# A change to a kernel

A Trainium2 kernel in raw Bass. Each change is traced through the code before it is run; then its result is given, and at the end why.

## The inputs

From the reference program:

~~~python
kernel_name = 'mk_gnn_preln_d4_gnn_r16_a83d61'
~~~

The reference program's inputs, by name, type and shape:

~~~text
x: float32 [3125, 128]
src: int32 [50000]
dst: int32 [50000]
edge_weight: float32 [50000]
L0_gnn_W0: float32 [128, 64]
L0_gnn_b0: float32 [64]
L0_gnn_W1: float32 [128, 64]
L0_gnn_b1: float32 [64]
L0_gnn_fc0: float32 [64, 1]
L0_gnn_bf0: float32 [1]
L0_gnn_fc1: float32 [64, 1]
L0_gnn_bf1: float32 [1]
L1_gnn_W_lin: float32 [128, 128]
L1_gnn_b_lin: float32 [128]
L1_gnn_W_att: float32 [256, 4]
L1_gnn_b_att: float32 [4]
L2_gnn_Wq1: float32 [128, 512]
L2_gnn_bq1: float32 [512]
L2_gnn_Wk1: float32 [128, 512]
L2_gnn_bk1: float32 [512]
L2_gnn_Wv1: float32 [128, 512]
L2_gnn_bv1: float32 [512]
L2_gnn_Ws1: float32 [128, 512]
L2_gnn_bs1: float32 [512]
L2_gnn_Wq2: float32 [512, 256]
L2_gnn_bq2: float32 [256]
L2_gnn_Wk2: float32 [512, 256]
L2_gnn_bk2: float32 [256]
L2_gnn_Wv2: float32 [512, 256]
L2_gnn_bv2: float32 [256]
L2_gnn_Ws2: float32 [512, 128]
L2_gnn_bs2: float32 [128]
L3_gnn_ln_gamma: float32 [128]
L3_gnn_ln_beta: float32 [128]
L3_gnn_W: float32 [128, 256]
L3_gnn_b: float32 [128]
~~~

## The kernel

This version passes the check below. Parts that the changes do not touch are left out, as marked.

~~~python
import concourse.bass as bass
from concourse import mybir
from contextlib import ExitStack
class Steps:
    def __init__(self, eng, sem, i, per, first=0):
        self.eng, self.sem, self.start, self.per, self.n = eng, sem, i * per + first, per, 0
    def did(self, ins):
        self.n += 1
        ins.then_inc(self.sem, 1)
    def link(self, ins):
        self.did(ins)
        self.eng.wait_ge(self.sem, self.start + self.n)
    def end(self):
        assert self.n == self.per, (self.n, self.per)
def gnn_stack(nc, a, out):
    f32, bf16, i32 = mybir.dt.float32, mybir.dt.bfloat16, mybir.dt.int32
    ALU, ACT, AX = mybir.AluOpType, mybir.ActivationFunctionType, mybir.AxisListType.X
    ds = bass.ds
    x_in, src_in, dst_in, w_in = a["x"], a["src"], a["dst"], a["edge_weight"]
    P, F = 128, 128
    N, E = x_in.shape[0], src_in.shape[0]
    NB = -(-N // P)
    NFULL = N // P
    NREST = N - NFULL * P
    NP = NB * P
# ... lines 26 to 29 left out
    S4 = 4
    U = S4 * HU
    G = -(-(E // P + NB) // U)
    T = G * U
    TQ = T // 4
    TP = T + 1 + (P * J - E) // P
    CB = 5
    CH = NB // CB
    CN = CB * P
    BIG = float(2.0 ** 120)
    NG = J // HU
# ... lines 41 to 44 left out
    with ctx:
# ... lines 46 to 54 left out
        relT_dram = [dram("relT_by_src", [T, P], bf16), dram("relT_by_dst", [T, P], bf16)]
# ... lines 56 to 61 left out
        t_k2 = dram("t_k2", [NP, 256])
        t_v2 = dram("t_v2", [NP, 256])
        t_h3 = dram("t_h3", [NP, F])
        x = sb("x_nodes", [P, NB, F])
        acc = sb("acc", [P, NB, 512])
        big = sb("big", [P, NB, 512])
        h2T = sb("h2T", [P, NP])
# ... lines 69 to 77 left out
        def view(base, at, shape, dt=f32):
            n = 1
            for s in shape:
                n *= s
            words = n if dt in (f32, i32) else n // 2
            v = base[:, at:at + words]
            if dt != f32:
                v = v.bitcast(dt)
            if len(shape) == 2:
                v = v.rearrange("p (a b) -> p a b", a=shape[0])
            if len(shape) == 3:
                v = v.rearrange("p (a b c) -> p a b c", a=shape[0], b=shape[1])
            return v
        def carve(at, shape, dt=f32):
            return view(work, at, shape, dt)
        accf = acc[:, :, :].rearrange("p a b -> p (a b)")
        bigf = big[:, :, :].rearrange("p a b -> p (a b)")
# ... lines 95 to 104 left out
        relB = carve(10240, [2, HU * P], bf16)
# ... lines 106 to 122 left out
        earlier = carve(7296, [2, HU * P], bf16)
# ... lines 124 to 188 left out
        hT = carve(1920, [CN])
# ... lines 190 to 192 left out
        ps = ctx.enter_context(nc.psum_tensor("ps", [P, 8, 512], f32))
        psf = ps[:, :, :].rearrange("p a b -> p (a b)")
        psum_blocks = psf[:, 0:NP].rearrange("p (b f) -> p b f", f=P)
# ... lines 196 to 200 left out
        rest = view(accf, 12000, [NB, 4])
        pE = sb("pE", [P, 2, HU, 4])
        zE = sb("zE", [P, 2, HU, 4])
        aS = sb("aS", [P, 2 * HU, 4])
        xl = bigf[:, 0:NP].rearrange("p (b f) -> p b f", f=F)
        q2 = bigf[:, 0:2 * NP].rearrange("p (b f) -> p b f", f=256)
        s2 = bigf[:, 2 * NP:3 * NP].rearrange("p (b f) -> p b f", f=F)
# ... lines 208 to 216 stand in the diff
        bv_part = carve(6528, [512], bf16)
        wlin = h2T[:, 384:512]
        watt = sb("watt", [P, 8])
        blinT = sb("blinT", [P, 1])
        battb = sb("battb", [P, 4])
        wq1 = sb("wq1", [P, 512])
        wk1 = h2T[:, 928:1440]
# ... lines 224 to 227 left out
        bs1T = sb("bs1T", [P, 4])
        bv4 = view(h2T, 2688, [4, 128])[0:12]
        bv12 = sb("bv12", [12, 4, 128], bf16)
        third = sb("third", [12, 4])
        w3 = h2T[:, 1440:1696]
# ... lines 233 to 238 stand in the diff
        w01 = h2T[:, 0:128]
        brow = h2T[:, 128:384].rearrange("p (a b) -> p a b", a=2)
        bf_b = sb("bf_b", [P, 2])
        s_cst = sem("constants_ready")
        s_x = sem("x_loaded")
# ... lines 244 to 251 left out
        s_gate = sem("pool_gate")
# ... lines 253 to 258 left out
        s_relB = [sem("rel_rows0"), sem("rel_rows1")]
        s_dloB = [sem("dlo_rows0"), sem("dlo_rows1")]
        s_gath = [sem(f"gathered{k}") for k in range(S4)]
        s_out = sem("out_written")
        s_wt = sem("weights_loaded")
        s_wT = sem("weights_transposed")
        s_wTe = sem("weights_transposed_copied")
        NWT = 38
        block = ctx.enter_context(nc.Block())
        NLN = 9
# ... lines 269 to 278 stand in the diff
            return t[ds(i * CN, CN), :].rearrange("(b p) f -> p b f", p=P)
        made = {}
        def ph(name):
            if name not in made:
                made[name] = sem(name)
            return made[name]
        rounds = {n: r for r, n in enumerate(("L0h1", "L0h2", "L1C", "L2A", "L2C", "L2D", "L2F", "L3"))}
        rel_rounds = {n: r for r, n in enumerate(("L1", "L1C", "L2A", "L2D"))}
        EARLIER = {"L0h2": 1, "L3": 2, "L2D": 1}
        SHARED = {"L0h1": "sum", "L0h2": "sum", "L3": "sum", "L2A": "dot", "L2D": "dot"}
        RING = {"L0h2": 0, "L1C": 1, "L2A": 2, "L2C": 3, "L2D": 4, "L2F": 5}
        CLOSED = {"L0h1": 1, "L0h2": 2, "L1C": 3, "L2F": 4, "L3": 5}
        KEPT = {"L0h1": 1, "L1C": 2, "L2C": 3}
        SCORED = {"L1": 1, "L2A": 2, "L2D": 3}
        TURNED = {"n0": 0, "n1": CH + 1, "n2": 2 * (CH + 1), "n3": 3 * (CH + 1), "n4": 4 * (CH + 1)}
# ... lines 294 to 301 stand in the diff
            return i * S4 + h
        def nth(name, i, h):
            return EARLIER.get(name, 0) * G * S4 + half_no(i, h)
        def sig(name, what):
            return ph(SHARED.get(name, name) + what)
# ... lines 307 to 309 left out
        def gathered(name, i):
            return (rounds[name] * G + i + 1) * HU * 16
        def rel_count(name, i, h):
            return (rel_rounds[name] * G * 2 + i * 2 + h // 2 + 1) * 16
        def loaded_blocks(engine, o, i, h):
            return [b for c in (0, QU) for b in nc.values_load_multi_w_load_instructions(
                blk[o][0:1, ds(i * U + h * HU + c, QU)], engines=[engine], min_val=0, max_val=NB - 1,
                skip_runtime_bounds_check_because="the sort counts block ends and takes the minimum with NB - 1")[1]]
        def tiles_of(i, h):
            return ds(i * U + h * HU, HU)
        def each_half(eng, half):
            with eng.Fori(0, G) as i:
                for h in range(S4):
                    half(i, h)
# ... lines 324 to 336 left out
        def _(sp):
# ... lines 338 to 346 left out
            def key_rows(o):
                sp.wait_ge(ph("keyT_written"), 16 * o + 16)
                with sp.Fori(0, NG // 2) as i:
                    for s in (0, 1):
                        sp.wait_ge(ph("key_rows_used"), o * NG + i * 2 + s + 1)
                        at = ds(i * 2 * HU + s * HU, HU)
                        sp.dma_start(loB[:, s, :], loT_dram[o][at, :].rearrange("t e -> (t e)").partition_broadcast(P)).then_inc(s_rowsB[s], 16)
# ... lines 354 to 359 left out
            for n, nm in enumerate(("b0", "b1", "fc0", "fc1")):
                v = a["L0_gnn_" + nm]
                v = v if n < 2 else v.rearrange("a b -> (a b)")
                sp.dma_start(brow[:, n // 2, (n % 2) * 64:(n % 2) * 64 + 64], v.partition_broadcast(P)).then_inc(s_w0, 16)
            for n in (0, 1):
                sp.dma_start(bf_b[:, n:n + 1], a[f"L0_gnn_bf{n}"].partition_broadcast(P)).then_inc(s_w0, 16)
# ... lines 366 to 384 left out
            with sp.Fori(0, CH) as i:
                sp.wait_ge(ph("n0_evac"), i + 2)
                sp.dma_start(table_rows(t_v0, i), vs).then_inc(ph("n0_table"), 16)
                sp.wait_ge(ph("n0_table"), i * 16 + 16)
                sp.sem_inc(ph("node_stored"), 1)
# ... lines 390 to 395 left out
            def rel_rows_out(o):
                sp.wait_ge(s_rele, 2 if o == 0 else 3)
                sp.dma_start(relT_dram[o].rearrange("(q r) e -> r q e", q=4), relTs[0:TQ, :, :]).then_inc(s_relw, 16)
                if o == 0:
                    sp.dma_start(dloT_dram.rearrange("(q r) e -> r q e", q=4), dloTs[0:TQ, :, :]).then_inc(s_relw, 16)
            def rel_rows(name, o):
                used = ph("rel_used")
                if name == "L1":
                    sp.sem_inc(used, 2)
                with sp.Fori(0, G) as i:
                    for h in range(S4):
                        sp.wait_ge(used, rel_rounds[name] * G * S4 + half_no(i, h) + 1)
                        rows_h = relT_dram[o][tiles_of(i, h), :].rearrange("t e -> (t e)")
                        sp.dma_start(relB[:, h % 2, :], rows_h.partition_broadcast(P)).then_inc(s_relB[h % 2], 16)
                        if name == "L1":
                            dlo_h = dloT_dram[tiles_of(i, h), :].rearrange("t e -> (t e)")
                            sp.dma_start(dloB[:, h % 2, :], dlo_h.partition_broadcast(P)).then_inc(s_dloB[h % 2], 16)
            def node_table(name, table, tile):
                with sp.Fori(0, CH) as i:
                    sp.wait_ge(ph("node_filled"), FILLED[name] + i + 1)
                    sp.dma_start(table_rows(table, i), tile).then_inc(ph(name + "_table"), 16)
                    sp.wait_ge(ph(name + "_table"), i * 16 + 16)
                    sp.sem_inc(ph("node_stored"), 1)
# ... lines 419 to 421 left out
            sp.dma_start(t_v1.rearrange("(b p) f -> p b f", p=P), acc[:, :, 64:129]).then_inc(ph("v1_table"), 16)
# ... lines 423 to 425 left out
            rel_rows("L1", 0)
# ... lines 427 to 433 left out
            rel_rows("L1C", 1)
            sp.wait_ge(ph("kept"), KEPT["L1C"])
            for i in range(CH):
                sp.wait_ge(ph("node_filled"), FILLED["n2"] + i + 1)
                sp.dma_start(table_rows(t_h2, i), hs2[i % 2]).then_inc(ph("n2_table"), 16)
                sp.wait_ge(ph("n2_table"), i * 16 + 16)
                sp.sem_inc(ph("node_stored"), 1)
# ... lines 441 to 458 stand in the diff
            sp.dma_start(out[NFULL * P:N, :], x[0:NREST, NFULL, :]).then_inc(s_out, 16)
            sp.wait_ge(s_out, 32)
        @block.gpsimd
        def _(pool):
            nc.gpsimd.memset(ident[:, :], 0.0).then_inc(s_cst, 1)
# ... lines 464 to 475 left out
            def gate(s, n):
                pool.wait_ge(s, n)
                pool.sem_inc(s_gate, 1)
            def scatter(o):
                def slots(i, h, free):
                    if free:
                        pool.wait_ge(s_sc[h], (o * (NG // NS) + i) * HU * 16)
                        pool.sem_inc(s_gate, 1)
                    pool.wait_ge(ph("rows_ready"), o * NG + i * NS + h + 1)
                    pool.sem_inc(s_gate, 1)
                    j = i * NS * HU + h * HU
                    at = slice(h * HU, (h + 1) * HU)
                    nc.gpsimd.tensor_copy(sc_idx[:, at], rowI[o][:, ds(j, HU)]).then_inc(s_cp, 1)
                    nc.gpsimd.tensor_copy(sc_rec[o][:, at, :], recE[o][:, ds(j, HU), :]).then_inc(s_cp, 1)
# ... lines 490 to 512 left out
            def gathers(name, o, table, width, landing):
                r = rounds[name]
                if name in RING and RING[name] == 0:
                    pool.sem_inc(ph("ring_free"), S4)
                def slots(i, h, again):
                    if again:
                        pool.wait_ge(s_gath[h], (r * G + i) * HU * 16)
                        pool.sem_inc(s_gate, 1)
                    nc.gpsimd.tensor_copy(idx_slot[:, h * HU:(h + 1) * HU],
                                          rec[o][:, tiles_of(i, h), 0].bitcast(i32)).then_inc(ph("indices"), 1)
# ... lines 523 to 540 left out
                with pool.Fori(1, G - 1) as i:
                    for h in range(S4):
                        half(i, h, (i, h + 1) if h < S4 - 1 else (i + 1, 0), True)
                for h in range(S4):
                    half(G - 1, h, (G - 1, h + 1) if h < S4 - 1 else None, True)
            gate(s_filled, 32)
            scatter(0)
            gate(s_rec, 16)
            gate(ph("n0_table"), CH * 16)
            gate(ph("rows_ready"), 2 * NG)
            gathers("L0h1", 0, t_v0, 128, ring)
            gate(ph("v1_table"), 16)
            gathers("L0h2", 0, t_v1, 65, ring)
            scatter(1)
            gate(ph("pos_written"), 16)
# ... lines 556 to 558 left out
                    bass.IndirectOffsetOnAxis(ap=node_pos[:, b:b + 1], axis=0)).then_inc(ph("node_values"), 16)
            gate(ph("xl_table"), 32)
            gathers("L1C", 1, t_xl, 140, ring140)
            gate(ph("n2_table"), 16 * CH)
            gate(ph("stage_free"), FREE["n2"])
# ... lines 564 to 573 stand in the diff
            gathers("L3", 1, t_h3, F, ring)
        @block.vector
        def _(dve):
            V = nc.vector
            flow = Steps(dve, ph("flow"), 0, 0)
            link = flow.link
            def bc(v, n):
                return v.unsqueeze(len(v.shape)).to_broadcast(list(v.shape) + [n])
            link(V.memset(kI, NP))
            link(V.memset(oI, NP))
# ... lines 584 to 641 left out
            def rows_of_edges(o):
# ... lines 643 to 653 left out
                def mask(i, s):
                    g = o * NG + i * 2 + s
                    dve.wait_ge(ph("compared"), g + 1)
                    V.tensor_tensor(earlier[:, s, :].rearrange("p (k e) -> p k e", e=P), psf[:, s * 1024:s * 1024 + HU * P].rearrange("p (k e) -> p k e", e=P),
                                    lower.unsqueeze(1).to_broadcast([P, HU, P]), ALU.mult).then_inc(ph("masked"), 1)
                def then(i, s):
# ... lines 660 to 674 left out
                    V.scalar_tensor_tensor(rowI[o][:, ds(i * 2 * HU + s * HU, HU)], low_, float(TP), high_, ALU.mult, ALU.add).then_inc(ph("rows_ready"), 1)
# ... lines 676 to 708 left out
            def sweep_one_hots(name, o, weighted):
                def half(i, h):
                    dve.wait_ge(sig(name, "_product"), nth(name, i, h) + 1)
                    s = h % 2
                    at = slice(s * HU, (s + 1) * HU)
                    if weighted:
                        one_hots(ohm[:, at, :], o, i, h).then_inc(sig(name, "_plain"), 1)
                        dve.wait_ge(sig(name, "_plain"), nth(name, i, h) + 1)
                        w = rec[o][:, tiles_of(i, h), 2:3].to_broadcast([P, HU, P])
                        V.tensor_tensor(oh[:, at, :], ohm[:, at, :], w, ALU.mult).then_inc(sig(name, "_onehot"), 1)
                    else:
                        one_hots(oh[:, at, :], o, i, h).then_inc(sig(name, "_onehot"), 1)
# ... lines 721 to 733 left out
            with dve.Fori(0, CH) as i:
                s = Steps(dve, ph("node_dve"), i, NLN, DONE["n0"])
                dve.wait_ge(ph("node_turned"), TURNED["n0"] + i + 1)
                layer_norm(s, x[:, ds(i * CB, CB), :], lambda: dve.wait_ge(ph("node_root"), ROOTS["n0"] + i + 1))
# ... lines 738 to 748 left out
            dve.wait_ge(ph("n0_table"), 16 * CH)
# ... lines 750 to 797 left out
            with dve.Fori(0, CH) as i:
                s = Steps(dve, ph("node_dve"), i, N1, DONE["n1"])
                dve.wait_ge(ph("node_turned"), TURNED["n1"] + i + 1)
                layer_norm(s, x[:, ds(i * CB, CB), :], lambda: dve.wait_ge(ph("node_root"), ROOTS["n1"] + i + 1))
                s.link(V.tensor_scalar(hs, hs, 0.0, None, ALU.max))
                dve.wait_ge(ph("node_mm"), MM["n1"] + i + 1)
# ... lines 804 to 806 left out
                pa = psf[:, 3072:3072 + CB * 8].rearrange("p (b f) -> p b f", f=8)
# ... lines 808 to 824 left out
            def scores_first(i, h):
# ... lines 826 to 830 left out
                dve.wait_ge(ph("L1_onehot"), half_no(i, h) + 1)
                dve.sem_inc(ph("rel_used"), 1)
                hi = ohhi1[:, s, :].rearrange("p (k b) -> p k b", b=26)[:, :, 0:NB]
                V.tensor_tensor(hi, bc(dhiF[:, tiles_of(i, h)], NB),
                                bval[:, 0:NB].unsqueeze(1).to_broadcast([P, HU, NB]), ALU.is_equal).then_inc(ph("L1_high"), 1)
# ... lines 836 to 927 left out
            def looked_up(name, i, h):
                v = looked[:, h % 2, :].rearrange("p (k f) -> p k f", f=4)
                dve.wait_ge(sig(name, "_looked"), half_no(i, h) + 3)
                V.tensor_reduce(v, ps[:, 7, 0:HU * 12].rearrange("p (k c f) -> p k f c", c=3, f=4), AX,
                                ALU.add).then_inc(ph(name + "_read"), 1)
                dve.wait_ge(ph(name + "_read"), half_no(i, h) + 2)
                return v
            def messages_first(i, h):
                s = h % 2
                dve.wait_ge(ph("L1C_looked"), half_no(i, h) + 1)
                rel_one_hots("L1C", i, h, ohTb[:, s, :]).then_inc(ph("rel_used"), 1)
                dve.wait_ge(ph("L1C_product"), half_no(i, h) + 1)
                one_hots(oh[:, s * HU:(s + 1) * HU, :], 1, i, h).then_inc(ph("L1C_onehot"), 1)
            def messages(i, h):
# ... lines 942 to 950 left out
                dve.wait_ge(ph("L1C_exp"), half_no(i, h) + 1)
# ... lines 952 to 965 left out
            dve.sem_inc(ph("node_stored"), 1)
            def norm_n2(i):
                s = Steps(dve, ph("node_dve"), i, N2, DONE["n2"])
                if i >= 2:
                    dve.wait_ge(ph("node_turned"), TURNED["n2"] + i)
                    dve.wait_ge(ph("node_stored"), STORED["n2"] + i)
                layer_norm(s, x[:, i * CB:(i + 1) * CB, :], lambda: dve.wait_ge(ph("node_root"), ROOTS["n2"] + i + 1), hs2[i % 2])
                s.link(V.tensor_scalar(hs2[i % 2], hs2[i % 2], 0.0, None, ALU.max))
                dve.sem_inc(ph("node_filled"), 1)
                s.end()
            def keep_n2(i):
# ... lines 977 to 980 left out
                V.tensor_tensor(node1[:, i * CB:(i + 1) * CB, 0:4], ps[:, 7, 0:CB * 4].rearrange("p (b f) -> p b f", f=4),
                                qk_rows[:, :, F].unsqueeze(1).to_broadcast([P, CB, 4]), ALU.add).then_inc(ph("n2_evac"), 1)
# ... lines 983 to 987 left out
            dve.wait_ge(ph("n2_evac"), CH * (CB + 1))
            link(V.tensor_copy(rest, node1[:, :, 0:4]))
            split(link, [node12[:, :, c, :] for c in range(3)], rest)
            dve.sem_inc(ph("stage_free"), 1)
            def scores_l2a(i, h, nxt):
# ... lines 993 to 1016 left out
                V.tensor_tensor(alpha[:, tiles_of(i, h), :], aS[:, sl, :], pl, ALU.add).then_inc(sig("L2A", "_scored"), 1)
            def one_hots_l2a(i, h):
                s = h % 2
                dve.wait_ge(sig("L2A", "_looked"), half_no(i, h) + 1)
                rel_one_hots("L2A", i, h, ohTq[:, s, :])
                rel_one_hots("L2A", i, h, ohT[:, s, :]).then_inc(ph("rel_used"), 1)
            def with_next(eng, half):
                with eng.Fori(0, G - 1) as i:
                    for h in range(S4):
                        half(i, h, (i, h + 1) if h < S4 - 1 else (i + 1, 0))
                for h in range(S4):
                    half(G - 1, h, (G - 1, h + 1) if h < S4 - 1 else None)
            one_hots_l2a(0, 0)
            with_next(dve, scores_l2a)
            dve.wait_ge(sig("L2A", "_scored"), G * S4 + 2)
# ... lines 1032 to 1043 left out
            def values_l2c(i, h, nxt):
                s = h % 2
                m = half_no(i, h)
                blocks = loaded_blocks(mybir.EngineType.DVE, 1, i, h)
                def add(k):
                    dve.wait_ge(ph("L2C_product"), m * HU + k + 1 + 4)
                    part = acc[:, ds(blocks[k], 1), :]
                    V.tensor_tensor(part, part, ps[:, k % 4, :].unsqueeze(1), ALU.add).then_inc(ph("L2C_added"), 1)
# ... lines 1052 to 1061 left out
                    dve.wait_ge(ph("L2C_added"), m * HU + k + 4)
                    add(k)
            link(V.tensor_scalar(flags, bc(deg[1][:, :], 12), 0.0, None, ALU.is_gt))
            dve.sem_inc(ph("flags_ready"), 1)
            weighted_one_hots(0, 0)
# ... lines 1067 to 1092 stand in the diff
            def scores_l2d(i, h, nxt):
                s = h % 2
                m = nth("L2D", i, h)
                sl = slice(s * HU, (s + 1) * HU)
                def total(k):
                    dve.wait_ge(sig("L2D", "_multiplied"), m * HU + k + 5)
                    V.tensor_reduce(aS[:, s * HU + k, 0:2], ps[:, k % 4, 0:2 * P].rearrange("p (h c) -> p h c", h=2), AX,
                                    ALU.add).then_inc(sig("L2D", "_reduced"), 1)
                dve.wait_ge(s_gath[h], gathered("L2D", i))
                for k in range(HU):
                    dve.wait_ge(sig("L2D", "_q"), m * HU + k + 1)
                    q = ps[:, k % 4, 0:2 * P]
                    V.tensor_tensor(q, q, ring256[:, h * HU + k, :], ALU.mult).then_inc(sig("L2D", "_multiplied"), 1)
                    if k > 0:
                        total(k - 1)
                    if k == 3 and nxt:
                        one_hots_l2d(*nxt)
                total(HU - 1)
                dve.sem_inc(ph("ring_free"), 1)
# ... lines 1112 to 1118 stand in the diff
            dve.wait_ge(ph("sm_back"), 6)
            link(V.memset(zero_b, 0.0))
            dve.sem_inc(ph("sums_zero"), 1)
            def mix(i, h):
                s = h % 2
                m = half_no(i, h)
                dve.wait_ge(ph("L2F_product"), m + 1)
                one_hots(ohv[:, s * HU:(s + 1) * HU, :], 1, i, h).then_inc(ph("L2F_onehot"), 1)
                V.tensor_copy(relw[:, s, :, 1:3], alpha[:, tiles_of(i, h), 0:2]).then_inc(ph("L2F_weights"), 1)
# ... lines 1128 to 1135 left out
            each_half(dve, mix)
            dve.wait_ge(ph("closed"), CLOSED["L2F"])
            link(V.tensor_tensor(x[:, :, :], x[:, :, :], psum_blocks, ALU.add))
            link(V.tensor_tensor(x[:, :, :], x[:, :, :], s2, ALU.add))
# ... lines 1140 to 1145 left out
            dve.sem_inc(ph("node_stored"), 1)
            with dve.Fori(0, CH) as i:
                s = Steps(dve, ph("node_dve"), i, N3, DONE["n3"])
                part = ds(i * CB, CB)
                dve.wait_ge(ph("node_turned"), TURNED["n3"] + i + 1)
                dve.wait_ge(ph("node_stored"), STORED["n3"] + i + 1)
                layer_norm(s, x[:, part, :], lambda: dve.wait_ge(ph("node_root"), ROOTS["n3"] + i * 2 + 1))
                s.link(V.tensor_scalar(hs, hs, 0.0, None, ALU.max))
                layer_norm(s, hs, lambda: dve.wait_ge(ph("node_root"), ROOTS["n3"] + i * 2 + 2))
# ... lines 1155 to 1157 left out
                dve.sem_inc(ph("node_filled"), 1)
                s.link(V.tensor_tensor(x[:, part, :], x[:, part, :], rows3[:, 2:3, :].to_broadcast([P, CB, F]), ALU.add))
                dve.wait_ge(ph("node_mm"), MM["n3"] + i + 1)
# ... lines 1161 to 1164 left out
            dve.sem_inc(ph("stage_free"), 1)
# ... lines 1166 to 1170 left out
            with dve.Fori(0, CH) as i:
                s = Steps(dve, ph("node_dve"), i, 2, DONE["n4"])
                part = ds(i * CB, CB)
                dve.wait_ge(ph("node_turned"), TURNED["n4"] + i + 1)
                s.link(V.tensor_tensor(hs, acc[:, part, 0:F], bc(sums[:, part, 3], F), ALU.mult))
                dve.wait_ge(ph("node_mm"), MM["n4"] + i + 1)
# ... lines 1177 to 1181 left out
        def _(act):
            A = nc.scalar
            act.sem_inc(ph("counts_kept"), 2)
            def keep_counts(o):
                act.wait_ge(ph("keyT_turned"), o + 1)
                A.activation(loTs[0:JQ, :, :].rearrange("p q e -> p (q e)"), ps[0:JQ, 7, :], ACT.Copy).then_inc(ph("keyT_copied"), 1)
                with act.Fori(0, NG // 2) as i:
                    for s in (0, 1):
                        act.wait_ge(ph("counted"), o * NG + i * 2 + s + 3)
                        A.activation(counts[:, :, ds(i * 2 * HU + s * HU, HU)],
                                     ps[:, 4 + s, 0:HU * NB].rearrange("p (k b) -> p b k", b=NB), ACT.Copy).then_inc(ph("counts_kept"), 1)
            def high_bases(o):
                act.wait_ge(ph("bases"), o + 1)
                with act.Fori(0, NG // 2) as i:
                    for s in (0, 1):
                        act.wait_ge(ph("found"), o * NG + i * 2 + s + 1)
                        A.activation(base_hi[:, s, :].rearrange("p (k b) -> p k b", b=NB), bases_of(i, s),
                                     ACT.Copy).then_inc(ph("base_high"), 1)
# ... lines 1200 to 1202 left out
            act.sem_inc(ph("node_stored"), 1)
            with act.Fori(0, CH) as i:
                act.wait_ge(ph("node_dve"), DONE["n0"] + i * NLN + VAR)
                A.activation(st[:, 32:32 + CB], st[:, 24:24 + CB], ACT.Sqrt).then_inc(ph("node_root"), 1)
                act.wait_ge(ph("node_turned"), TURNED["n0"] + i + 2)
                act.wait_ge(ph("node_mm"), MM["n0"] + i + 1)
                A.activation(hT, psf[:, 0:CN], ACT.Copy).then_inc(ph("node_hT"), 1)
                act.wait_ge(ph("node_mm"), MM["n0"] + i + 2)
                act.wait_ge(ph("node_stored"), STORED["n0"] + i + 1)
                A.activation(vs.rearrange("p b f -> p (b f)"), psf[:, 1024:1024 + CN], ACT.Copy).then_inc(ph("n0_evac"), 1)
# ... lines 1213 to 1216 left out
            A.activation(relTs[0:TQ, :, :].rearrange("p q e -> p (q e)"), ps[0:TQ, 7, :], ACT.Copy).then_inc(s_rele, 1)
            act.wait_ge(s_relp, 2)
            A.activation(dloTs[0:TQ, :, :].rearrange("p q e -> p (q e)"), ps[0:TQ, 6, :], ACT.Copy).then_inc(s_rele, 1)
            act.wait_ge(s_w0, 128)
            for hop in (0, 1):
                act.wait_ge(ph("l0e_sum"), hop + 1)
                A.activation(l0_small[:, 4, 0:NB], l0_small[:, 3, 0:NB], ACT.Sigmoid,
                             bias=bf_b[:, hop:hop + 1]).then_inc(ph("l0e_gate"), 1)
# ... lines 1225 to 1229 left out
            A.activation(w3T[:, :, :].rearrange("p a b -> p (a b)"), ps[:, 5, 0:256], ACT.Copy).then_inc(s_wTe, 1)
# ... lines 1231 to 1237 left out
            A.activation(qk_rows[:, 3, :], ps[:, 6, 129:258], ACT.Copy).then_inc(s_wTe, 1)
            act.sem_inc(ph("n1_xlT"), 1)
            with act.Fori(0, CH) as i:
                act.wait_ge(ph("node_dve"), DONE["n1"] + i * (NLN + 3) + VAR)
                A.activation(st[:, 32:32 + CB], st[:, 24:24 + CB], ACT.Sqrt).then_inc(ph("node_root"), 1)
                act.wait_ge(ph("node_turned"), TURNED["n1"] + i + 2)
                act.wait_ge(ph("n1_xlT"), i + 1)
                A.activation(hT, psf[:, 0:CN], ACT.Copy).then_inc(ph("node_hT"), 1)
                act.wait_ge(ph("n1_xlT"), i + 2)
                A.activation(xlT, psf[:, 2048:2048 + CN], ACT.Identity, bias=blinT[:, 0:1]).then_inc(ph("n1_xlTe"), 1)
            def softmax(n, H, show, factor=1.0):
                act.wait_ge(ph("sm_keys_turned"), n + 1)
                A.activation(keyR[0:TQ, :], ps[0:TQ, 4, :], ACT.Copy).then_inc(ph("sm_keys_copied"), 1)
                act.wait_ge(ph("sm_ends_turned"), n + 1)
                A.activation(rows[0:H, 0, 0:TQ], ps[0:H, 5, 0:TQ], ACT.Copy)
                A.activation(rows[0:H, 1, 0:TQ], ps[0:H, 5, P:P + TQ], ACT.Copy).then_inc(ph("sm_ends_copied"), 1)
# ... lines 1254 to 1256 left out
                if not show:
                    for h in range(H):
                        act.wait_ge(ph("sm_returned"), (0, 0, 4)[n] + h + 1)
                        A.activation(alpha[:, :, h].rearrange("p (r q) -> p q r", q=4),
                                     ps[:, h, 0:T].rearrange("p (q r) -> p q r", q=4), ACT.Copy, scale=factor).then_inc(ph("sm_back"), 1)
# ... lines 1262 to 1264 left out
            A.activation(relTs[0:TQ, :, :].rearrange("p q e -> p (q e)"), ps[0:TQ, 7, :], ACT.Copy).then_inc(s_rele, 1)
            def exp_l1c(i, h):
                act.wait_ge(ph("L1C_dve"), half_no(i, h) * 5 + 3)
                A.activation(pE[:, h % 2, :, 0:4], zE[:, h % 2, :, :], ACT.Exp).then_inc(ph("L1C_exp"), 1)
            each_half(act, exp_l1c)
            for i in range(CH):
                act.wait_ge(ph("node_dve"), DONE["n2"] + i * N2 + VAR)
                A.activation(st[:, 32:32 + CB], st[:, 24:24 + CB], ACT.Sqrt).then_inc(ph("node_root"), 1)
                act.wait_ge(ph("node_turned"), TURNED["n2"] + i + 2)
                A.activation(h2T[:, i * CN:(i + 1) * CN], psf[:, 0:CN], ACT.Copy).then_inc(ph("node_hT"), 1)
            def sum_heads(i, h):
# ... lines 1276 to 1278 left out
                for k in range(HU):
                    act.wait_ge(sig("L2A", "_multiplied"), m * HU + k + 5)
                    for hd in (2, 3):
                        q = prod[:, k % 4, hd * P:(hd + 1) * P]
                        ins = A.activation(q, q, ACT.Copy, accum_out=aS[:, s * HU + k, hd:hd + 1])
                    ins.then_inc(ph("L2A_summed"), 1)
            act.sem_inc(sig("L2A", "_scored"), 2)
            each_half(act, sum_heads)
            softmax(1, 4, False)
            def weigh_heads(i, h):
                s = h % 2
                m = half_no(i, h)
                act.wait_ge(ph("L2C_weights"), m * 2 + 2)
                act.wait_ge(ph("L2C_plain"), m + 1)
                for k in range(HU):
                    act.wait_ge(ph("L2C_product"), m * HU + k + 1)
                    for hd in range(1, 4):
                        ins = A.activation(ohw[:, k % 4, hd * P:(hd + 1) * P], ohm[:, s * HU + k, :], ACT.Copy,
                                           scale=relw[:, s, k, 1 + hd:2 + hd])
                    ins.then_inc(ph("L2C_scaled"), 1)
            each_half(act, weigh_heads)
            def keep_flags(i):
                act.wait_ge(ph("n2b_fl"), i + 1)
                A.activation(flT[0:12, i % 2, :], psf[0:12, 1024:1024 + CN], ACT.Copy).then_inc(ph("n2b_flT"), 1)
            act.wait_ge(ph("kept"), KEPT["L2C"])
            keep_flags(0)
            for i in range(CH):
# ... lines 1306 to 1314 stand in the diff
                m = half_no(i, h)
                act.wait_ge(ph("L2F_weights"), m + 1)
                act.wait_ge(s_gath[h], gathered("L2F", i))
                for k in range(HU):
                    act.wait_ge(ph("L2F_taken"), m * HU + k + 1)
                    A.activation(mixed[:, k % 4, :], ring256[:, h * HU + k, 0:F], ACT.Copy,
                                 scale=relw[:, s, k, 1:2]).then_inc(ph("L2F_scaled"), 1)
            each_half(act, scale_l2f)
# ... lines 1323 to 1325 left out
            with act.Fori(0, CH) as i:
                for n in (0, 1):
                    act.wait_ge(ph("node_dve"), DONE["n3"] + i * (2 * NLN + 4) + n * NLN + VAR)
                    A.activation(st[:, 32:32 + CB], st[:, 24:24 + CB], ACT.Sqrt).then_inc(ph("node_root"), 1)
                act.wait_ge(ph("node_turned"), TURNED["n3"] + i + 2)
                act.wait_ge(ph("node_mm"), MM["n3"] + i)
                A.activation(hT, psf[:, 0:CN], ACT.Copy).then_inc(ph("node_hT"), 1)
            with act.Fori(0, CH) as i:
                act.wait_ge(ph("node_turned"), TURNED["n4"] + i + 2)
                act.wait_ge(ph("node_mm"), MM["n4"] + i)
                A.activation(hT, psf[:, 0:CN], ACT.Copy).then_inc(ph("node_hT"), 1)
        @block.tensor
        def _(pe):
# ... lines 1339 to 1359 left out
            def find(o):
                def compare(i, s):
# ... lines 1362 to 1364 left out
                    for k in range(HU):
                        at = s * 1024 + k * P
# ... lines 1367 to 1369 left out
                def add_up(i, s):
# ... lines 1371 to 1374 left out
                    for k in range(HU):
                        to = ps[:, 4 + s, k * NB:(k + 1) * NB]
# ... lines 1377 to 1381 left out
                end = NG // 2 - 1
# ... lines 1383 to 1398 left out
            def sweep_sums(name, o, width, degrees=False):
# ... lines 1400 to 1403 left out
                def half(i, h):
                    blocks = loaded_blocks(mybir.EngineType.PE, o, i, h)
# ... lines 1406 to 1429 left out
            with pe.Fori(0, CH) as i:
                pe.wait_ge(ph("node_dve"), DONE["n0"] + i * NLN + NLN)
# ... lines 1432 to 1434 left out
                pe.wait_ge(ph("node_hT"), HT["n0"] + i + 1)
# ... lines 1436 to 1472 left out
            pe.wait_ge(ph("node_turned"), TURNED["n1"] + 1)
# ... lines 1474 to 1481 left out
            for h in range(4):
                at = ps[:, 7, h * 129:(h + 1) * 129] if h < 3 else ps[:, 6, 0:129]
                M.matmul(at, wqT[:, h, :], wkT[:, h, :], start=True, stop=True)
            for h in range(4):
                at = ps[:, 5, h * 129:(h + 1) * 129] if h < 3 else ps[:, 6, 129:258]
# ... lines 1487 to 1489 left out
            with pe.Fori(0, CH) as i:
                pe.wait_ge(ph("node_dve"), DONE["n1"] + i * (NLN + 3) + NLN)
                transposes().then_inc(ph("node_turned"), 1)
                pe.wait_ge(ph("node_hT"), HT["n1"] + i + 1)
# ... lines 1494 to 1501 left out
            def score(i, h):
                s = h % 2
                m = half_no(i, h)
                blocks = loaded_blocks(mybir.EngineType.PE, 0, i, h)
                pe.wait_ge(ph("L1_onehot"), m + 1)
                pe.wait_ge(ph("L1_picked"), m + 1)
                for k in range(HU):
                    bank, at = 2 * s + k // 4, (k % 4) * 104
# ... lines 1510 to 1544 left out
            def look_up(name, i, h, blocks, one_hots):
                pe.wait_ge(ph("rel_used"), rel_rounds[name] * G * S4 + half_no(i, h) + 3)
                pe.wait_ge(ph(name + "_read"), half_no(i, h) + 1)
# ... lines 1548 to 1564 left out
            def sums_c(i, h):
                m = half_no(i, h)
                blocks = blocks_of(1, i, h)
# ... lines 1568 to 1578 left out
            for i in range(CH):
                pe.wait_ge(ph("node_dve"), DONE["n2"] + i * N2 + NLN)
                if i:
                    pe.wait_ge(ph("node_hT"), HT["n2"] + i)
# ... lines 1583 to 1585 left out
                pe.wait_ge(ph("node_hT"), HT["n2"] + i + 1)
# ... lines 1587 to 1592 left out
            pe.wait_ge(ph("stage_free"), FREE["n2"])
# ... lines 1594 to 1598 left out
            def queries_l2a(i, h):
                s = h % 2
                m = half_no(i, h)
                blocks = blocks_of(1, i, h)
                pe.wait_ge(ph("rel_used"), rel_rounds["L2A"] * G * S4 + m + 3)
                for k in range(HU):
                    pe.wait_ge(sig("L2A", "_multiplied"), m * HU + k + 1)
                    M.matmul(ps[:, k % 4, :].unsqueeze(1), ohT[:, s, k * P:(k + 1) * P], big[:, ds(blocks[k], 1), :],
                             start=True, stop=True).then_inc(sig("L2A", "_q"), 1)
                look_up("L2A", i, h, blocks, ohTq)
            each_half(pe, queries_l2a)
# ... lines 1610 to 1613 left out
            def values_l2c(i, h):
                m = half_no(i, h)
# ... lines 1616 to 1620 left out
                    M.matmul(ps[:, k % 4, :], ring[:, h * HU + k, :], ohw[:, k % 4, :], start=True, stop=True).then_inc(ph("L2C_product"), 1)
                pe.wait_ge(ph("L2C_product"), m * HU + HU + 4)
                pe.sem_inc(ph("ring_free"), 1)
            each_half(pe, values_l2c)
            def turn_flags(i):
# ... lines 1626 to 1635 stand in the diff
                for h in range(4):
                    if h > 1:
                        pe.wait_ge(ph("n2b_h1"), i * 4 + h - 1)
                    by_nodes(2048 - 1024 * (h % 2),
                             [(wv1[:, h * P:(h + 1) * P],
                               lambda c, w: acc[:, i * CB + c // P:i * CB + (c + w) // P, h * P:(h + 1) * P]),
                              (ws1[:, h * P:(h + 1) * P], lambda c, w: h2T[:, i * CN + c:i * CN + c + w]),
                              (bv12[:, h, :], lambda c, w: flT[0:12, i % 2, c:c + w])]).then_inc(ph("n2b_o"), 1)
                pe.wait_ge(ph("n2b_h1"), i * 4 + 4)
                if i + 1 < CH:
# ... lines 1646 to 1658 stand in the diff
                blocks = blocks_of(1, i, h)
                pe.wait_ge(ph("rel_used"), rel_rounds["L2D"] * G * S4 + half_no(i, h) + 3)
                for k in range(HU):
                    pe.wait_ge(sig("L2D", "_reduced"), m * HU + k + 1)
                    last = M.matmul(ps[:, k % 4, 0:256].unsqueeze(1), ohT[:, s, k * P:(k + 1) * P], q2[:, ds(blocks[k], 1), :],
                                    start=True, stop=True)
# ... lines 1665 to 1671 stand in the diff
            pe.sem_inc(ph("L2F_product"), 2)
            pe.sem_inc(ph("L2F_taken"), 4)
            open_sums(7, True)
            def sums_f(i, h):
                m = half_no(i, h)
                blocks = blocks_of(1, i, h)
                pe.wait_ge(ph("L2F_onehot"), m + 1)
                for k in range(HU):
                    pe.wait_ge(ph("L2F_mixed"), m * HU + k + 1)
                    M.matmul(psum_blocks[:, ds(blocks[k], 1), :], ohv[:, (h % 2) * HU + k, :], mixed[:, k % 4, :].unsqueeze(1),
# ... lines 1682 to 1684 left out
            each_half(pe, sums_f)
            open_sums(7, False).then_inc(ph("closed"), 1)
            with pe.Fori(0, CH) as i:
                pe.wait_ge(ph("node_dve"), DONE["n3"] + i * (2 * NLN + 4) + 2 * NLN + 1)
                transposes().then_inc(ph("node_turned"), 1)
                pe.wait_ge(ph("node_hT"), HT["n3"] + i + 1)
# ... lines 1691 to 1693 left out
            with pe.Fori(0, CH) as i:
                pe.wait_ge(ph("node_dve"), DONE["n4"] + i * 2 + 1)
                transposes().then_inc(ph("node_turned"), 1)
                pe.wait_ge(ph("node_hT"), HT["n4"] + i + 1)
# ... lines 1698 to 1714 left out
~~~

## The check

Each version is built for the chip and then run in the instruction-level simulator with its race detector on. The run must end, and the outputs must be finite and agree with the reference within bounds. A version can fail by a data race, a semaphore race, a deadlock, NaN or inf, wrong values, a read of memory that it has not written, or a refusal by the build. The simulator fills memory that was never written with NaN and refuses most reads of bytes that still belong to an earlier tile.

## Change 1, to the kernel above

~~~diff
--- before.py
+++ after.py
@@ -208,9 +208,8 @@
         kv = bigf[:, 3 * NP:3 * NP + CB * 512].rearrange("p (b f) -> p b f", f=512)
         xlT = carve(3200, [CN])
         qT = carve(3840, [2, CN])
-        h1T = carve(2560, [4, CN])
         flT = carve(5120, [2, CN], bf16)
-        wl2 = carve(7552, [4, 896])
+        wk2 = carve(7552, [4, 256])
         rec_s_words = rec[0][:, :, :].rearrange("p t w -> p (t w)")
         bl2 = rec_s_words[:, 0:896]
         flags = rec_s_words[:, 896:896 + 12 * NB].rearrange("p (b f) -> p b f", f=12)
@@ -233,6 +232,9 @@
         wqT = carve(4608, [4, P])
         wkT = view(h2T, 1696, [4, 129])
         qk_w = wq1
+        wq2 = [view(wq1, 0, [2, 256]), view(bigf, 3 * NP + CB * 512, [2, 256])]
+        wvs2 = view(h2T, 0, [4, 384])
+        late_h = view(h2T, 1536, [2, 512])
         qk_b = sb("qk_b", [P, 4])
         w3T = sb("w3T", [P, 2, 128])
         rows3 = sb("rows3", [P, 4, 128])
@@ -269,10 +271,9 @@
         VAR = 6
         N1 = NLN + 3
         N2 = NLN
-        N2B = 3 * CB
         N3 = 2 * NLN + 4
         DONE, at_ = {}, 0
-        for stage, per in (("n0", NLN), ("n1", N1), ("n2", N2), ("n2b", N2B), ("n3", N3), ("n4", 2)):
+        for stage, per in (("n0", NLN), ("n1", N1), ("n2", N2), ("n3", N3), ("n4", 2)):
             DONE[stage] = at_
             at_ += CH * per
         def table_rows(t, i):
@@ -294,8 +295,8 @@
         ROOTS = {"n0": 0, "n1": CH, "n2": 2 * CH, "n3": 3 * CH}
         HT = {"n0": 0, "n1": CH, "n2": 2 * CH, "n3": 3 * CH, "n4": 4 * CH}
         MM = {"n0": 0, "n1": CH + 1, "n3": 2 * CH + 1, "n4": 3 * CH + 1}
-        STORED = {"n0": 0, "n2": CH + 1, "n2b": 2 * CH + 2, "n3": 3 * CH + 3}
-        FILLED = {"n2": 0, "n2b": CH, "n3": 2 * CH}
+        STORED = {"n0": 0, "n2": CH + 1, "n2b": 2 * CH + 2, "late": 3 * CH + 3, "n3": 3 * CH + 3 + G}
+        FILLED = {"n2": 0, "n2b": CH, "late": 2 * CH, "n3": 2 * CH + G}
         FREE = {"n2": 1, "n2b": 2, "n3": 3}
         ROOTD = float(F) ** -0.5
         def half_no(i, h):
@@ -441,18 +442,41 @@
             sp.wait_ge(ph("stage_free"), FREE["n2"])
             rel_rows("L2A", 1)
             sp.wait_ge(ph("scored"), SCORED["L2A"])
-            for n, (c, nm) in enumerate(((0, "q"), (256, "k"), (512, "v"), (768, "s"))):
+            sp.dma_start(wk2, a["L2_gnn_Wk2"].rearrange("(h p) f -> p h f", p=P)).then_inc(ph("wl2"), 16)
+            for n in (0, 1):
+                sp.dma_start(wq2[n], a["L2_gnn_Wq2"][n * 256:n * 256 + 256, :].rearrange("(h p) f -> p h f", p=P)).then_inc(ph("wl2"), 16)
+            for c, nm in ((0, "q"), (256, "k"), (512, "v"), (768, "s")):
                 w = 128 if nm == "s" else 256
-                sp.dma_start(wl2[:, :, c:c + w], a[f"L2_gnn_W{nm}2"].rearrange("(h p) f -> p h f", p=P)).then_inc(ph("wl2"), 16)
                 sp.dma_start(bl2[:, c:c + w], a[f"L2_gnn_b{nm}2"].partition_broadcast(P)).then_inc(ph("wl2"), 16)
-            with sp.Fori(0, CH) as i:
+            for i in range(CH):
                 sp.wait_ge(ph("node_filled"), FILLED["n2b"] + i + 1)
-                sp.dma_start(table_rows(t_k2, i), kv[:, :, 0:256]).then_inc(ph("n2b_table"), 16)
-                sp.dma_start(table_rows(t_v2, i), kv[:, :, 256:512]).then_inc(ph("n2b_table"), 16)
-                sp.wait_ge(ph("n2b_table"), i * 32 + 32)
+                sp.dma_start(table_rows(t_k2, i), kv[:, :, 256 * (i % 2):256 * (i % 2) + 256]).then_inc(ph("n2b_table"), 16)
+                sp.wait_ge(ph("n2b_table"), i * 16 + 16)
                 sp.sem_inc(ph("node_stored"), 1)
             sp.wait_ge(ph("stage_free"), FREE["n2b"])
-            rel_rows("L2D", 1)
+            def rel_row_l2d(i, h):
+                sp.wait_ge(ph("rel_used"), rel_rounds["L2D"] * G * S4 + half_no(i, h) + 1)
+                rows_h = relT_dram[1][tiles_of(i, h), :].rearrange("t e -> (t e)")
+                sp.dma_start(relB[:, h % 2, :], rows_h.partition_broadcast(P)).then_inc(s_relB[h % 2], 16)
+            def values_out(i, blocks):
+                sp.wait_ge(ph("node_filled"), FILLED["late"] + i + 1)
+                sp.sem_inc(s_gate, 1)
+                sp.dma_start(t_v2[ds(i * 2 * P, blocks * P), :].rearrange("(b p) f -> p b f", p=P),
+                             kv[:, 0:blocks, 256:512]).then_inc(ph("v2_table"), 16)
+                sp.wait_ge(ph("v2_table"), i * 16 + 16)
+                sp.sem_inc(ph("node_stored"), 1)
+            rel_row_l2d(0, 0)
+            rel_row_l2d(0, 1)
+            sp.dma_start(wvs2[:, :, 0:256], a["L2_gnn_Wv2"].rearrange("(h p) f -> p h f", p=P)).then_inc(ph("wl2"), 16)
+            sp.dma_start(wvs2[:, :, 256:384], a["L2_gnn_Ws2"].rearrange("(h p) f -> p h f", p=P)).then_inc(ph("wl2"), 16)
+            for h in (2, 3):
+                rel_row_l2d(0, h)
+            with sp.Fori(1, G) as i:
+                for h in range(S4):
+                    rel_row_l2d(i, h)
+                    if h == 1:
+                        values_out(i - 1, 2)
+            values_out(G - 1, NB - 2 * (G - 1))
             node_table("n3", t_h3, vs)
             sp.wait_ge(ph("final"), 1)
             sp.dma_start(out[0:NFULL * P, :].rearrange("(b p) f -> p b f", p=P), x[:, 0:NFULL, :]).then_inc(s_out, 16)
@@ -564,10 +588,11 @@
             gathers("L2A", 1, t_h2, F, ring)
             gate(ph("scored"), SCORED["L2A"])
             gathers("L2C", 1, t_h2, F, ring)
-            gate(ph("n2b_table"), 32 * CH)
+            gate(ph("n2b_table"), 16 * CH)
             gate(ph("stage_free"), FREE["n2b"])
             gathers("L2D", 1, t_k2, 256, ring256)
             gate(ph("scored"), SCORED["L2D"])
+            gate(ph("v2_table"), 16 * G)
             gathers("L2F", 1, t_v2, 256, ring256)
             gate(ph("n3_table"), 16 * CH)
             gate(ph("stage_free"), FREE["n3"])
@@ -1067,26 +1092,35 @@
             with_next(dve, values_l2c)
             dve.wait_ge(ph("L2C_added"), G * U + 4)
             dve.sem_inc(ph("kept"), 1)
-            dve.wait_ge(ph("wl2"), 128)
+            dve.wait_ge(ph("wl2"), 112)
             link(V.tensor_scalar(bl2[:, 0:256], bl2[:, 0:256], ROOTD, None, ALU.mult))
             dve.sem_inc(ph("node_stored"), 1)
             for i in range(CH):
-                s = Steps(dve, ph("node_dve"), i, N2B, DONE["n2b"])
                 for b in range(CB):
-                    dve.wait_ge(ph("n2b_mm"), (i * CB + b) + 1)
-                    if b == 0:
-                        dve.wait_ge(ph("node_stored"), STORED["n2b"] + i + 1)
-                    pa, pb = ps[:, 6 * ((i * CB + b) % 2), :], ps[:, 6 * ((i * CB + b) % 2) + 1, :]
-                    s.did(V.scalar_tensor_tensor(q2[:, ds(i * CB + b, 1), :], pa[:, 0:256].unsqueeze(1), ROOTD, bl2[:, 0:256].unsqueeze(1),
-                                                 ALU.mult, ALU.add))
-                    s.did(V.tensor_tensor(kv[:, b, 0:256], pa[:, 256:512], bl2[:, 256:512], ALU.add))
-                    s.did(V.tensor_tensor(kv[:, b, 256:512], pb[:, 0:256], bl2[:, 512:768], ALU.add))
-                    V.tensor_tensor(s2[:, ds(i * CB + b, 1), :], pb[:, 256:384].unsqueeze(1), bl2[:, 768:896].unsqueeze(1),
+                    n = i * CB + b
+                    dve.wait_ge(ph("n2b_mm"), n + 1)
+                    if b == 0 and i >= 2:
+                        dve.wait_ge(ph("node_stored"), STORED["n2b"] + i)
+                    V.tensor_tensor(kv[:, b, 256 * (i % 2):256 * (i % 2) + 256], ps[:, 6 * (n % 2), 0:256], bl2[:, 256:512],
                                     ALU.add).then_inc(ph("n2b_evac"), 1)
                 dve.wait_ge(ph("n2b_evac"), i * CB + CB + 2)
                 dve.sem_inc(ph("node_filled"), 1)
-                s.end()
             dve.sem_inc(ph("stage_free"), 1)
+            for n in range(NB):
+                dve.wait_ge(ph("n2b_mm"), NB + n + 1)
+                V.scalar_tensor_tensor(q2[:, n, :], ps[:, 4 + n % 4, 0:256], ROOTD, bl2[:, 0:256], ALU.mult, ALU.add).then_inc(ph("n2b_evac"), 1)
+            dve.wait_ge(ph("n2b_evac"), 2 * NB + 2)
+            dve.sem_inc(ph("q2_ready"), 1)
+            def late_values(i, n):
+                dve.wait_ge(ph("late_mm"), i * 2 + n + 1)
+                if n == 0:
+                    dve.wait_ge(ph("node_stored"), STORED["late"] + i)
+                V.tensor_tensor(kv[:, n, 256:512], ps[:, 4 + n, 0:256], bl2[:, 512:768], ALU.add)
+                V.tensor_tensor(s2[:, ds(i * 2 + n, 1), :], ps[:, 4 + n, 256:384].unsqueeze(1), bl2[:, 768:896].unsqueeze(1),
+                                ALU.add).then_inc(ph("late_evac"), 1)
+            def late_filled(i, blocks):
+                dve.wait_ge(ph("late_evac"), i * 2 + blocks + 2)
+                dve.sem_inc(ph("node_filled"), 1)
             def one_hots_l2d(i, h):
                 dve.wait_ge(sig("L2D", "_looked"), nth("L2D", i, h) + 1)
                 rel_one_hots("L2D", i, h, ohT[:, h % 2, :]).then_inc(ph("rel_used"), 1)
@@ -1112,7 +1146,17 @@
                 dve.wait_ge(sig("L2D", "_reduced"), m * HU + HU + 4)
                 V.tensor_copy(alpha[:, tiles_of(i, h), 0:2], aS[:, sl, 0:2]).then_inc(sig("L2D", "_scored"), 1)
             one_hots_l2d(0, 0)
-            with_next(dve, scores_l2d)
+            with dve.Fori(0, G - 1) as i:
+                for h in range(S4):
+                    scores_l2d(i, h, (i, h + 1) if h < S4 - 1 else (i + 1, 0))
+                    if h % 2:
+                        late_values(i, h // 2)
+                late_filled(i, 2)
+            for h in range(S4):
+                scores_l2d(G - 1, h, (G - 1, h + 1) if h < S4 - 1 else None)
+                if h == 1:
+                    late_values(G - 1, 0)
+                    late_filled(G - 1, 1)
             dve.wait_ge(sig("L2D", "_scored"), 2 * G * S4 + 2)
             dve.sem_inc(ph("scored"), 1)
             softmax(2, 1, 2, False)
@@ -1306,9 +1350,18 @@
                 for h in range(4):
                     act.wait_ge(ph("n2b_o"), i * 4 + h + 1)
                     at = 2048 - 1024 * (h % 2)
-                    A.activation(h1T[:, h, :], psf[:, at:at + CN], ACT.Relu, bias=bs1T[:, h:h + 1]).then_inc(ph("n2b_h1"), 1)
+                    A.activation(acc[:, i * CB:(i + 1) * CB, h * P:(h + 1) * P], psf[:, at:at + CN].rearrange("p (b f) -> p b f", f=P),
+                                 ACT.Relu, bias=bs1T[:, h:h + 1]).then_inc(ph("n2b_h1"), 1)
                 if i + 1 < CH:
                     keep_flags(i + 1)
+            act.wait_ge(ph("stage_free"), FREE["n2b"])
+            def late_in(i, n):
+                act.wait_ge(ph("late_evac"), i * 2 + n + 1)
+                A.activation(late_h[:, n, :].unsqueeze(1), acc[:, ds(i * 2 + n, 1), :], ACT.Copy).then_inc(ph("late_in"), 1)
+            with act.Fori(0, G - 1) as i:
+                for n in (0, 1):
+                    late_in(i, n)
+            late_in(G - 1, 0)
             softmax(2, 2, False, 0.5)
             def scale_l2f(i, h):
                 s = h % 2
@@ -1626,10 +1679,14 @@
                 for b in range(CB):
                     last = M.transpose(psf[0:12, 1024 + b * P:1024 + (b + 1) * P], flags[:, i * CB + b, :], ident[:, :])
                 last.then_inc(ph("n2b_fl"), 1)
+            def by_heads(n, to, weights):
+                for h in range(4):
+                    last = M.matmul(to, acc[:, n, h * P:(h + 1) * P], weights(h), start=h == 0, stop=h == 3)
+                return last
             pe.wait_ge(ph("flags_ready"), 1)
             pe.wait_ge(ph("kept"), KEPT["L2C"])
             turn_flags(0)
-            pe.wait_ge(ph("wl2"), 128)
+            pe.wait_ge(ph("wl2"), 112)
             pe.sem_inc(ph("n2b_evac"), 2)
             for i in range(CH):
                 pe.wait_ge(ph("n2b_flT"), i + 1)
@@ -1646,13 +1703,19 @@
                     turn_flags(i + 1)
                 for b in range(CB):
                     pe.wait_ge(ph("n2b_evac"), i * CB + b + 1)
-                    first_bank = 6 * ((i * CB + b) % 2)
-                    for h in range(4):
-                        M.matmul(ps[:, first_bank, :], h1T[:, h, b * P:(b + 1) * P], wl2[:, h, 0:512], start=h == 0, stop=h == 3)
-                    for h in range(4):
-                        last = M.matmul(ps[:, first_bank + 1, 0:384], h1T[:, h, b * P:(b + 1) * P], wl2[:, h, 512:896], start=h == 0, stop=h == 3)
-                    last.then_inc(ph("n2b_mm"), 1)
+                    by_heads(i * CB + b, ps[:, 6 * ((i * CB + b) % 2), 0:256], lambda h: wk2[:, h, :]).then_inc(ph("n2b_mm"), 1)
+            for n in range(NB):
+                if n >= 4:
+                    pe.wait_ge(ph("n2b_evac"), NB + 2 + n - 3)
+                by_heads(n, ps[:, 4 + n % 4, 0:256], lambda h: wq2[h // 2][:, h % 2, :]).then_inc(ph("n2b_mm"), 1)
+            pe.wait_ge(ph("q2_ready"), 1)
             pe.wait_ge(ph("stage_free"), FREE["n2b"])
+            pe.sem_inc(ph("late_evac"), 2)
+            def late(i, n):
+                pe.wait_ge(ph("late_in"), i * 2 + n + 1)
+                for h in range(4):
+                    last = M.matmul(ps[:, 4 + n, 0:384], late_h[:, n, h * P:(h + 1) * P], wvs2[:, h, :], start=h == 0, stop=h == 3)
+                last.then_inc(ph("late_mm"), 1)
             def queries_l2d(i, h):
                 s = h % 2
                 m = nth("L2D", i, h)
@@ -1665,7 +1728,16 @@
                     last.then_inc(sig("L2D", "_q"), 1)
                 pe.wait_ge(sig("L2D", "_q"), m * HU + HU)
                 pe.sem_inc(sig("L2D", "_looked"), 1)
-            each_half(pe, queries_l2d)
+            pe.wait_ge(ph("wl2"), 144)
+            with pe.Fori(0, G - 1) as i:
+                for h in range(S4):
+                    queries_l2d(i, h)
+                    if h % 2 == 0:
+                        late(i, h // 2)
+            for h in range(S4):
+                queries_l2d(G - 1, h)
+                if h == 0:
+                    late(G - 1, 0)
             softmax(2, 2, False)
             pe.wait_ge(ph("sums_zero"), 3)
             pe.wait_ge(ph("sm_back"), 6)
~~~

### Trace

1. The diff, hunk by hunk:
 - Views: `h1T` and `wl2` go, and `wk2` takes the start of `wl2`. `wq2` sits in `wq1` and the end of `big`. `wvs2` and `late_h` sit in `h2T`.
 - Counts: `N2B` leaves `node_dve`. `STORED` and `FILLED` gain "late".
 - SP: seven loads on `wl2` instead of eight, K tables alternating halves of `kv`, two later loads, and `values_out` inside the L2D row loop.
 - Pool: `n2b_table` gate 16*CH, new gate on `v2_table`.
 - DVE: evacuates K only, then a Q phase, then `late_values` within L2D.
 - ACT: h1 goes into `acc` in place; new `late_in`.
 - PE: K matmuls in banks 0 and 6, Q matmuls in banks 4 to 7, `late` matmuls in banks 4 and 5, split L2D loop.

2. Sizes. HU*P fills the 1024-word halves, so HU = 8 and U = 32. `late_filled(G - 1, 1)` beside `values_out(G - 1, NB - 2 * (G - 1))` fits NB = 2G-1. NB is a multiple of 5 and at most 26 (the `b=26` view), with T = 32G at most 512. NB = 25, G = 13, CH = 5 satisfies all of this. The definitions of J and HU are left out, but the steps below use mainly n and the bank formula.

3. New views. `big` holds 12800 words per partition. `kv` is 9600 to 12160 and `wq2[1]` is 12160 to 12672, inside it and disjoint from q2 (0 to 6400) and s2 (6400 to 9600). `wvs2` is `h2T` 0 to 1536 and `late_h` 1536 to 2560, inside 3200. No overlap among the new views.

4. Is `h2T` still read as L2's layer input when `wvs2` is loaded or `late_h` is written? SP and ACT both wait `stage_free` at FREE["n2b"] = 2. DVE increments it after all 25 K evacuations, each after PE's K matmul. The `by_nodes` reads of `h2T` come earlier on PE, and the Trainium skill states that matmuls complete in program order. Closed.

5. In-place h1. `by_nodes` for head h reads `acc` columns h*P of chunk i; ACT overwrites exactly those after `n2b_o` reaches i*4+h+1. Other heads read other columns. K matmuls read `acc` after `wait_ge(ph("n2b_h1"), i * 4 + 4)`. Closed.

6. `wl2` counts: wk2 one, wq2 two, biases four, total 7*16 = 112, which DVE and PE wait for. The two `wvs2` loads follow `stage_free`, so they cannot fill the 112. PE then waits 144 = 9*16 before the late work. Closed.

7. `node_stored`: n0 and n2 give 6 each, so 12 = STORED["n2b"]. The DVE credit makes 13. At i = 2 the wait is 14, meaning store 0 is done, and that store's half (i % 2 = 0) is being reused. At the end the count is 18 = STORED["late"]; late trip i waits 18+i, store i-1. Then 31 = STORED["n3"]. `FILLED` is 5, 10, 23 likewise. Closed.

8. K phase on PE. `pe.sem_inc(ph("n2b_evac"), 2)` gives two credits. K block n waits n+1, which means n-1 DVE evacuations, hence blocks 0 to n-2. Block n uses bank 0 for even n and bank 6 for odd n, so its predecessor n-2 in the same bank has been read. For n = 0 and 1 the credit suffices. The last block, n = 24, waits for 25, which covers evacuations 0 to 22 only. The evacuation of block 23, in bank 6, is not covered. Inside the K loop this is correct.

9. Q phase on PE, directly after:
 `for n in range(NB):`, `if n >= 4: pe.wait_ge(ph("n2b_evac"), NB + 2 + n - 3)`, then `by_heads(n, ps[:, 4 + n % 4, 0:256], ...)`.
 n = 0 writes bank 4, n = 1 bank 5, n = 2 bank 6, n = 3 bank 7, all without any wait. n = 4 waits 28, which is 25 K and one Q evacuation. From there the count is right: n = 24 waits 48, which is 21 Q evacuations, covering block 20 in the same bank.

10. Are banks 4 and 5 free at n = 0 and 1? They held `by_nodes` results at 2048, and ACT's reading of them is covered by `n2b_h1` at i*4+4. Free.

11. Is bank 6 free at n = 2? Its last user is K block 23. DVE reads it by `V.tensor_tensor(kv[:, b, ...], ps[:, 6 * (n % 2), 0:256], bl2[:, 256:512], ALU.add)` with n = 23, after `n2b_mm` reaches 24. PE's latest wait on `n2b_evac` before Q block 2 is 25, which leaves evacuation 23 open by step 8. Between K block 24 and Q block 2 PE has only the matmuls of K 24, Q 0 and Q 1, whose waits are on nothing. No other semaphore carries DVE's completion of block 23 to PE: `stage_free` and `q2_ready` are waited only after the whole Q loop, and `n2b_h1` is an ACT count from before.
 The two accesses are a DVE read and a PE write of the same columns 0:256 of bank 6, with nothing ordering them. Any other odd NB gives the same picture, with NB-2 the odd block left over; for even NB it would be NB-1.

12. Could elapsed time order them? PE does twelve matmuls between, so the read may well finish first, but that is no order. The Trainium skill says that a PE write against a VectorE read in one bank and quadrant needs a semaphore guard, since the hardware does not arbitrate. The finding stands as an unordered access.

13. Bank 7 at n = 3: within this stage no K or `by_nodes` uses it, and DVE has gone through L2C since any earlier reader. Nothing found. The Q-phase evacuation order on DVE follows `n2b_mm` NB+n+1 and is sound.

14. Late work. PE's `late(i, n)` waits `late_in` i*2+n+1, and ACT's `late_in` waits `late_evac` i*2+n+1, with credits 2. So bank 4+n and `late_h[:, n]` were released by the evacuation two back. Queries use banks 0 to 3. `q2_ready` covers every Q evacuation before banks 4 and 5 are rewritten. Sound.

15. Could SP and DVE block each other in L2D? SP waits `node_filled` of trip i-1 after issuing rows (i,0) and (i,1). DVE reaches that increment after prefetching only (i,0). DVE's need for (i,2) comes after that increment. No cycle.

16. Forecast. Counts, lifetimes and the late pipeline hold. The Q phase enters bank 6 without waiting for the last odd K block's evacuation, on the straight path and visible to a detector that looks for ordering. A data race is the expected first failure.

Verdict before the run: it fails with a data race (chance of passing: 8 in 100).

### Result

The version failed with a data race.

~~~text
PsumBankConflict: PSUM bank conflict (core 0): PE WRITE(ps) and the earlier DVE READ(ps) both use PSUM bank 6, partitions 0-31, and nothing orders them: the earlier instruction is DVE instruction #4612 and engine PE is only synchronized with DVE instructions through #4611.
Prior Instruction I-9436 : DVE TensorTensor wait:S[n2b_mm]>=24 out=[dt.float32@big_set+11136:[[12800, 128], [1, 256]]] in=[dt.float32@ps_set+3072:[[4096, 128], [1, 256]], dt.float32@rec_s_set+256:[[1248, 128], [1, 256]]] op=AluOpType.add  update:S[n2b_evac]++1
Current Instruction I-17393 :  PE Matmult out=[dt.float32@ps_set+3072:[[4096, 128], [1, 256]]] in=[dt.float32@wq1_set:[[512, 128], [1, 256]], dt.float32@acc_set+1024:[[12800, 128], [1, 128]]] start_tensor_calc=True stop_tensor_calc=False tile_size=(128, 128) tile_position=(0, 0) 
~~~

## Trying a fix

Step 11 found this: the prior DVE instruction, #4612, is its K block 23, with `n2b_mm` >= 24 and `ps` word 3072, bank 6; the PE matmul is Q block 2, head 0. The wait must reach NB + 1 = 26. The existing formula gives 26 at n = 2 and 27 at n = 3, so lowering its threshold suffices.

~~~diff
--- before.py
+++ after.py
@@ -1706,5 +1706,5 @@
                     by_heads(i * CB + b, ps[:, 6 * ((i * CB + b) % 2), 0:256], lambda h: wk2[:, h, :]).then_inc(ph("n2b_mm"), 1)
             for n in range(NB):
-                if n >= 4:
+                if n >= 2:
                     pe.wait_ge(ph("n2b_evac"), NB + 2 + n - 3)
                 by_heads(n, ps[:, 4 + n % 4, 0:256], lambda h: wq2[h // 2][:, h % 2, :]).then_inc(ph("n2b_mm"), 1)
~~~

The count 26 is two credits and 24 K evacuations, so block 23 has left bank 6 before Q block 2 writes it. The wait for 27 at n = 3 asks for block 24, whose matmul is already issued, and DVE's way to it needs only stores that do not depend on Q blocks, so no deadlock follows. The main risk is a second fault in the late values or in the overlaid views beside left-out lines. Chance of passing: 77 in 100.

The patched version passed the check.

The run confirms that the wait closes the conflict in bank 6 and that no further fault shows in the simulator; the patched version was not run on a chip. It is a cure: at n = 2 the wait covers block 23. At n = 3 the wait for 27 adds order that bank 7 does not need, giving up the overlap of Q block 3 with the evacuation of K block 24. The change's hunks all stay.

## Why change 1 failed

The rule, from the Trainium skill's PSUM page, is that a TensorE write and a VectorE access in one bank and quadrant must be ordered. The page says the chip does not arbitrate and colliding reads return wrong data, so an overlap there would do harm; whether this timing overlaps is not run. The earlier kernel went from its K loop to `pe.wait_ge(ph("stage_free"), FREE["n2b"])`, so no write followed unguarded.

The trace in hindsight. The forecast of the trace was right, and by the true cause. Steps 8, 9 and 11 decided it. Step 11 has one slip: it gives K 24, Q 0 and Q 1 as matmuls "whose waits are on nothing", yet K block 24 waits `n2b_evac` 25, the value the same step uses; Q 0 and Q 1 have none. Step 2 inferred HU, G and NB around left-out lines; the message's 12800-word `big_set` row, NB * 512, confirms NB = 25. The doubts closed in steps 4 to 7, 14 and 15 are settled in the simulator only by the patched version, which differs from the failing one in one line.

To carry over. When a new matmul phase reuses PSUM banks of an earlier phase, work out for each first write into a bank which instructions of the other engines TensorE's waits so far prove finished. Check that every earlier ScalarE or VectorE access to the same bank and quadrant is among them. Waits that lag by a credit leave the last evacuations of the earlier phase open.
